# A change to a kernel

A Trainium2 kernel in raw Bass. Each change is traced through the code before it is run; then its result is given, and at the end why.

## The inputs

The reference program's inputs, by name, type and shape:

~~~text
x: float32 [16, 128, 256]
ctx_512: float32 [16, 128, 64]
g_xattn: float32 [2]
g_ffn: float32 [2]
L0_xattn_Wc: float32 [256, 256]
L0_xattn_bc: float32 [256]
L0_ffn_w_gate: float32 [256, 1024]
L0_ffn_w_up: float32 [256, 1024]
L0_ffn_w_down: float32 [1024, 256]
L1_ffn_gate_w: float32 [8, 256]
L1_ffn_gate_b: float32 [8]
L1_ffn_w1: bfloat16 [8, 176, 256]
L1_ffn_w2: bfloat16 [8, 256, 176]
L1_ffn_w3: bfloat16 [8, 176, 256]
L1_ffn_sw1: bfloat16 [176, 256]
L1_ffn_sw2: bfloat16 [256, 176]
L1_ffn_sw3: bfloat16 [176, 256]
~~~

## The kernel

This version passes the check below. Parts that the changes do not touch are left out, as marked.

~~~python
from contextlib import ExitStack
import numpy as np
import concourse.bass as bass
from concourse import mybir
ALU = mybir.AluOpType
ACT = mybir.ActivationFunctionType
F32 = mybir.dt.float32
F32R = mybir.dt.float32r
BF16 = mybir.dt.bfloat16
AX = mybir.AxisListType
def flamingo_block(nc, x, ctx_kv, ctx_t, g_x, g_f, wc_t, bc, w_up, w_down, gate_w_t, gate_b, w13, w2, out):
    B, T, D = x.shape
    C = ctx_kv.shape[2]
    P = 128
    assert T == P and D == 2 * P and C == 64
    KT = D // P
    G0, HD0 = 4, 16
    G1, HD1 = 8, 8
    HPG = 4
    BLK = 32
    ROW = BLK // 2
    I0 = w_down.shape[0]
    E = gate_b.shape[0]
    EI = 176
    I1 = (E + 1) * EI
    NT1 = -(-I1 // P)
    PAIR = 2 * EI
    EPS = 1e-5
    LEAD = 4
    NX = 6
    assert I0 == 8 * P and E == 8
    ctx = ExitStack()
    with ctx:
        def sb(name, shape, dt=F32):
            return ctx.enter_context(nc.sbuf_tensor(name, shape, dt))
        def sem(name):
            return ctx.enter_context(nc.semaphore(name))
        up_hi = sb("up_hi", [P, KT, 2 * I0], F32R)
        up_lo = sb("up_lo", [P, KT, 2 * I0], F32R)
        down_hi = sb("down_hi", [P, I0 // P, D], F32R)
        down_lo = sb("down_lo", [P, I0 // P, D], F32R)
        wc_hi = sb("wc_hi", [P, KT, D], F32R)
        wc_lo = sb("wc_lo", [P, KT, D], F32R)
        w13_r = sb("w13_r", [P, KT, 2 * I1 + E], F32R)
        gate_hi = w13_r[:, :, 2 * I1:2 * I1 + E]
        gate_lo = sb("gate_lo", [P, KT, E], F32R)
        w2_r = sb("w2_r", [P, NT1, D], F32R)
        gate_raw = sb("gate_raw", [P, KT, E])
        gb = sb("gb", [P, E])
        bcg = sb("bcg", [P, D])
        graw = sb("graw", [P, 4])
        tg = sb("tg", [P, 4])
        ident = sb("ident", [P, P])
        neg_half = sb("neg_half", [P, 1])
        half = sb("half", [P, E])
        tie = sb("tie", [P, 2, E, E], BF16)
        xr = [sb(f"xr_{s}", [P, D]) for s in range(NX)]
        v1 = [sb(f"v1_{b}", [P, G1, BLK]) for b in range(2)]
        cl = [sb(f"cl_{b}", [P, C]) for b in range(2)]
        x0 = [sb(f"x0_{b}", [P, D]) for b in range(2)]
        y = sb("y", [P, D])
        ct = [sb(f"ct_{b}", [P, C]) for b in range(2)]
        v0 = [sb(f"v0_{b}", [P, G0, BLK]) for b in range(2)]
        k0a = [sb(f"k0a_{s}", [P, G0, T], F32R) for s in range(2)]
        k0b = [sb(f"k0b_{s}", [P, G0, T], F32R) for s in range(2)]
        k1 = [sb(f"k1_{s}", [P, G1, T], F32R) for s in range(2)]
        a_stat = sb("a_stat", [P, 6])
        a_mv = sb("a_mv", [P, 2])
        a_ve = sb("a_ve", [P, 1])
        a_rs = sb("a_rs", [P, 1])
        a_xn = sb("a_xn", [P, D])
        q0a = sb("q0a", [P, HPG, G0, BLK])
        q0b = sb("q0b", [P, HPG, G0, BLK])
        q1 = sb("q1", [P, HPG, G1, BLK])
        mx = sb("mx", [P, 2, 4, HPG])
        mt = sb("mt", [2 * 4 * HPG, P], F32R)
        qt = [sb(f"qt{b}", [P, 2, HPG * T], F32R) for b in range(2)]
        pt = sb("pt", [P, G1, HPG * T])
        ot = sb("ot", [P, 2, HPG * T])
        rec = sb("rec", [P, HPG, G1])
        on = sb("on", [P, D])
        ao_hi = sb("ao_hi", [P, KT, P], F32R)
        ao_lo = sb("ao_lo", [P, KT, P], F32R)
        f_stat = sb("f_stat", [P, 6])
        f_mv = sb("f_mv", [P, 2])
        f_ve = sb("f_ve", [P, 1])
        f_rs = sb("f_rs", [P, 1])
        f_xn = sb("f_xn", [P, D])
        at_hi = [sb(f"at_hi{b}", [P, KT, P], F32R) for b in range(2)]
        at_lo = [sb(f"at_lo{b}", [P, KT, P], F32R) for b in range(2)]
        HW = NT1 * P
        work = sb("work", [P, 2 * HW + 2 * I0])
        hid = [work[:, HW * b:HW * (b + 1)] for b in range(2)]
        sg = [work[:, 2 * HW + I0 * b:2 * HW + I0 * (b + 1)] for b in range(2)]
        ht_hi = sb("ht_hi", [P, NT1, P], F32R)
        ht_lo = sb("ht_lo", [P, NT1, P], F32R)
        CH = 512
        NG = CH // 4
        pmax = sb("pmax", [P, 2, NG])
        pmin = sb("pmin", [P, 2, NG])
        lose = sb("lose", [P, 2, 2, NG], BF16)
        both = sb("both", [P, 2, NG], BF16)
        lead = sb("lead", [P, 2, NG], BF16)
        keep = sb("keep", [P, 2, CH], BF16)
        rt = sb("rt", [P, 10, E])
        cmp = sb("cmp", [P, 2, E, E], BF16)
        rank = sb("rank", [P, E])
        cw = [sb(f"cw{b}", [P, E]) for b in range(2)]
        half_bank = [[ctx.enter_context(nc.psum_tensor(f"bank{h}{b}", [P, 512], F32)) for b in range(2)]
                     for h in range(4)]
        QK, PV, UP, DOWN = half_bank
        kd0a = nc.dram_tensor("kd0a", (G0, 2, HD0, B * T), F32, kind="Internal").ap()
        kd0b = nc.dram_tensor("kd0b", (G0, HD0, B * T), F32, kind="Internal").ap()
        kd1 = nc.dram_tensor("kd1", (G1, 3, HD1, B * T), F32, kind="Internal").ap()
        names = """
        ld_kt ld_small ld_up ld_down ld_wc ld_w13 ld_w2 scratch_k0 scratch_k1
        c_mem c_sel c_oh c_tg c_hi c_kh c_kl c_lo c_vec c_late c_k1
        xb_done v0_done v1_done
        a_stats a_mvd a_veps a_rstd a_norm a_q_hi a_q_hi2 a_q_lo a_qt_ps a_qt_ps2 a_qt a_qt2
        a_m a_r a_mt_ps a_mt a_s a_e
        a_pv a_ot a_otT a_rec a_on a_onT a_aohi a_aolo a_proj a_out
        f_stats f_mvd f_veps f_rstd f_norm f_xt_ps f_at_hi f_at_lo
        f_g0 f_u0 f_g1 f_u1 f_sg0 f_sg1 f_h0 f_h1
        f_gx1 f_ux1 f_sgx1 f_hx1 f_gx2 f_ux2 f_sgx2 f_hx2 f_gx3 f_ux3 f_sgx3 f_hx3
        f_abs0 f_abs1 f_pairs0 f_pairs1 f_first0 f_first1 f_second0 f_second1 f_cmp0 f_cmp1 f_lead0 f_lead1 f_cmp2 f_cmp3 f_rank f_keep0 f_keep1 f_hm0 f_hm1
        f_sh f_lg f_sgs f_hs f_r2 f_r3 f_r4 f_r5 f_r6 f_r7 f_r8 f_r9 f_r11 f_cw
        f_t0 f_t1 f_t2 f_t3 f_th0 f_th1 f_th2 f_th3 f_tl0 f_tl1 f_tl2 f_tl3 f_y f_out
        """.split()
        S = {n: sem(n) for n in names}
        ld_x = [sem(f"ld_x{b}") for b in range(2)]
        ld_ct = [sem(f"ld_ct{b}") for b in range(2)]
        ld_m = [sem(f"ld_m{b}") for b in range(2)]
        ld_cl = [sem(f"ld_cl{b}") for b in range(2)]
        ld_k0 = [sem(f"ld_k0{s}") for s in range(2)]
        ld_k1 = [sem(f"ld_k1{s}") for s in range(2)]
        st_y = sem("st_y")
        def wait(eng, name, n):
            eng.wait_ge(S[name], n + 1)
        def wait_before(eng, name, n, back=1):
            if n >= back:
                eng.wait_ge(S[name], n + 1 - back)
        def wait_part(eng, name, n, k):
            eng.wait_ge(S[name], 8 * n + k)
        SLOT = 20000
        TIMES = {
            "Pool": {
                (0, 0): [-15000, -14999, -10496, -1576, -1575],
                (0, 1): [-12565, -12564, -9814, -5533],
                (1, 0): [18632],
                (1, 1): [11838],
                (2, 0): [31094, 31095, 47595, 49321, 50573],
                (2, 1): [30923, 30924, 37097, 37098, 37289, 37438, 37589, 41658, 43145],
                (3, 0): [55922, 56685, 56686],
                (3, 1): [50053],
                "one_hot_1": [-14199],
                "late_constants": [-7829],
                "load_w13": [45000],
                "load_w2": [22346],
            },
            "Act": {
                (0, 0): [-2525, -2524, 2141],
                (0, 1): [-2580, -1918, 1054, 1178],
                (1, 0): [11579, 16631, 18206, 20385, 21777, 22019, 24894, 29235],
                (1, 1): [11053, 16063, 19285, 22101, 22212, 22832, 24053, 24054, 25522, 25758, 27915, 28572],
                (2, 0): [42310, 50008, 53019, 56531, 58415],
                (2, 1): [42225, 47367, 51807, 53210, 55296, 56805],
                (3, 0): [59841, 63075, 66082],
                (3, 1): [57130, 58962, 65811, 68905, 71876, 72168, 73704],
                "prepare": [1023],
                "round_keys": [7257],
                "round_up": [12373],
                "round_down": [45546],
            },
            "PE": {
                (0, 0): [-3011, 3429, 4743, 6848, 8003],
                (0, 1): [-2825, -2824, 943, 1661, 3314, 5009, 6789, 7817, 8937, 9089],
                (1, 0): [13189, 13757, 15851, 17195, 20380, 22309, 26401, 27950, 30027, 30300],
                (1, 1): [11653, 16451, 17183, 19005, 21765, 23153, 25030, 25714, 26970, 28099, 28100, 29615],
                (2, 0): [41161, 44330, 45550, 47182, 49606, 49786, 51148, 52503, 53285, 53383],
                (2, 1): [41709, 44728, 45305, 47205, 51933, 52514, 55943, 55944],
                (3, 0): [57444, 60603, 67366, 67649, 68973, 70573, 70574],
                (3, 1): [56237, 56338, 56423, 56430, 56610, 56611, 57087, 58334, 58813, 61857, 69188, 69189, 69190, 69481, 70307, 71527, 73263, 73614, 74015, 74911, 74912, 75319],
            },
            "DVE": {
                (0, 0): [-11563, -7620, -4487, 4131, 4132, 5936, 6699],
                (0, 1): [-10872, -10304, -5612, 1702, 2714, 4412, 5234, 5848, 5996, 6545, 6594],
                (1, 0): [24794, 25487, 26361, 27863],
                (1, 1): [27084, 27101, 27102],
                (2, 0): [38110, 39630, 41077, 42741, 47418, 50295, 52454, 54534, 55792, 55935],
                (2, 1): [39758, 39759, 41391, 42853, 52941, 52942, 54016, 56072, 56828, 57736],
                (3, 0): [56744, 60881, 60882, 61611, 63012, 64710, 66503, 68783],
                (3, 1): [56711, 57292, 60659, 66279, 67064, 67323, 69162, 72755, 76036],
                "prepare": [-2515],
                "split_keys": [13618],
                "split_up": [22778],
                "split_down": [58931],
            },
        }
        units = [(0, i) for i in range(LEAD)]
        for i in range(B - LEAD):
            units += [(1, i), (0, LEAD + i)]
        units += [(1, i) for i in range(B - LEAD, B)]
        at = {u: n for n, u in enumerate(units)}
        def merge(name, halves, once=()):
            steps = []
            for n, (L, i) in enumerate(units):
                for h, half in enumerate(halves):
                    run = half(i, L)
                    next(run)
                    steps += [(SLOT * n + t, n, h, run) for t in TIMES[name][h, L]]
            steps += [(TIMES[name][part.__name__][0], -1, 0, part()) for part in once]
            for *_, run in sorted(steps, key=lambda s: s[:3]):
                next(run, None)
        def use(i):
            return i // 2 + 1
        kt_raw = pt[0:C, 4:8, :].rearrange("p g t -> p (g t)")
        kh, kl = (t[0:C, :, :].rearrange("p k n -> p (k n)") for t in (down_hi, down_lo))
        HEAD = 2 * T
        wc_raw = ot[:, 0, :].rearrange("p (k n) -> p k n", k=KT)
        up_raw = [work[:, 2 * I0 * k:2 * I0 * (k + 1)] for k in range(KT)]
        down_raw = pt[:, 4:8, :].rearrange("p g (k n) -> p (g k) n", n=D)
        block = ctx.enter_context(nc.Block())
        G = [G0, G1]
        HD = [HD0, HD1]
        @block.sync
        def _(sp):
            def load_x(i, s):
                sp.dma_start(x0[s][:, :], x[i]).then_inc(ld_x[s], 16)
            def load_ct(i, s):
                sp.dma_start(ct[s][:, :], ctx_kv[i]).then_inc(ld_ct[s], 16)
            def load_cl(i, s):
                sp.dma_start(cl[s][:, :], ctx_kv[i]).then_inc(ld_cl[s], 16)
            def first_k0(i, s, hi, lo):
                cols = slice(T * i, T * (i + 1))
                for g in range(G0):
                    rows = slice(HD0 * g, HD0 * (g + 1))
                    for r in (BLK * g, BLK * g + HD0):
                        sp.dma_start(k0a[s][r:r + HD0, g, :].bitcast(F32), hi[rows, cols]).then_inc(ld_k0[s], 16)
                    if lo is not None:
                        sp.dma_start(k0b[s][BLK * g:BLK * g + HD0, g, :].bitcast(F32), lo[rows, cols])\
                            .then_inc(ld_k0[s], 16)
            def load_k0(i, s):
                for g in range(G0):
                    sp.dma_start(k0a[s][BLK * g:BLK * (g + 1), g, :].bitcast(F32),
                                 kd0a[g].rearrange("a d (b t) -> (a d) b t", t=T)[:, i, :]).then_inc(ld_k0[s], 16)
                    sp.dma_start(k0b[s][BLK * g:BLK * g + HD0, g, :].bitcast(F32),
                                 kd0b[g].rearrange("d (b t) -> d b t", t=T)[:, i, :]).then_inc(ld_k0[s], 16)
            def load_k1(i, s):
                for g in range(G1):
                    r = BLK * (g % 4)
                    sp.dma_start(k1[s][r:r + 3 * HD1, g, :].bitcast(F32),
                                 kd1[g].rearrange("a d (b t) -> (a d) b t", t=T)[:, i, :]).then_inc(ld_k1[s], 16)
            sp.dma_start(kt_raw[:, 0:HEAD], ctx_t[:, 0:HEAD]).then_inc(S["ld_kt"], 16)
            load_x(0, 0)
            sp.dma_start(graw[:, 0:2], g_x.partition_broadcast(P)).then_inc(S["ld_small"], 16)
            sp.dma_start(graw[:, 2:4], g_f.partition_broadcast(P)).then_inc(S["ld_small"], 16)
            sp.dma_start(bcg[:, :], bc.partition_broadcast(P)).then_inc(S["ld_small"], 16)
            sp.dma_start(gb[:, :], gate_b.partition_broadcast(P)).then_inc(S["ld_small"], 16)
            sp.dma_start(gate_raw[:, :, :], gate_w_t.rearrange("(k p) e -> p k e", p=P)).then_inc(S["ld_small"], 16)
            sp.wait_ge(S["c_mem"], 9)
            sp.wait_ge(S["c_kh"], 1)
            first_k0(0, 0, kh.bitcast(F32), None)
            load_x(1, 1)
            load_ct(0, 0)
            load_ct(1, 1)
            for k in range(KT):
                sp.dma_start(up_raw[k], w_up[k * P:(k + 1) * P, :]).then_inc(S["ld_up"], 16)
            sp.wait_ge(S["c_kl"], 1)
            sp.wait_ge(S["c_oh"], 2)
            first_k0(1, 1, kh.bitcast(F32), kl.bitcast(F32))
            def stage_keys():
                sp.wait_ge(S["c_kh"], 2)
                for a in range(2):
                    sp.dma_start(kd0a[:, a], kh.bitcast(F32)).then_inc(S["scratch_k0"], 16)
                sp.wait_ge(S["c_kl"], 2)
                sp.dma_start(kd0b.rearrange("g d n -> (g d) n"), kl.bitcast(F32)).then_inc(S["scratch_k0"], 16)
                sp.wait_ge(S["scratch_k0"], 16 * 3)
            def stage_rest():
                sp.dma_start(down_raw, w_down.rearrange("(k p) n -> p k n", p=P)).then_inc(S["ld_down"], 16)
                for a, part in enumerate((kh, kh, kl)):
                    sp.dma_start(kd1[:, a], part.bitcast(F32)).then_inc(S["scratch_k1"], 16)
            def first_keys_1():
                for s in range(2):
                    load_cl(s, s)
                sp.wait_ge(S["c_k1"], 2)
                sp.wait_ge(S["scratch_k1"], 16 * 3)
                for s in range(2):
                    load_k1(s, s)
            def norm_read(L, i):
                if i + 2 < B and L == 0:
                    wait(sp, "a_norm", at[L, i])
                    wait(sp, "xb_done", i)
                    wait(sp, "v0_done", i)
                    load_x(i + 2, i % 2)
                    load_ct(i + 2, i % 2)
                elif i + 2 < B:
                    wait(sp, "v1_done", i)
                    load_cl(i + 2, i % 2)
            def keys_read(L, i):
                if i + 2 < B:
                    wait_part(sp, "a_s", at[L, i], 8)
                    if L == 0:
                        load_k0(i + 2, i % 2)
                    else:
                        load_k1(i + 2, i % 2)
            def maxima(L, i):
                if L == 1:
                    wait(sp, "a_mt", at[L, i])
                    b = at[L, i] % 2
                    for t in range(2):
                        rows = slice(HPG * 4 * t, HPG * 4 * (t + 1))
                        sp.dma_start(qt[b][3 * HD1:P:BLK, t, :].bitcast(F32), mt[rows, :].bitcast(F32))\
                            .then_inc(ld_m[i % 2], 16)
            def result(L, i):
                if L == 1:
                    wait(sp, "f_out", at[L, i])
                    sp.dma_start(out[i], y[:, :]).then_inc(st_y, 16)
            for t in range(len(units) + 3):
                for h, step in ((0, norm_read), (1, keys_read), (0, maxima), (3, result)):
                    if 0 <= t - h < len(units):
                        step(*units[t - h])
                if t == 0:
                    stage_keys()
                if t == 1:
                    stage_rest()
                if t == 2:
                    first_keys_1()
            sp.wait_ge(st_y, 16 * B)
        @block.gpsimd
        def _(pool):
            pool.memset(ident[:, :], 0.0).then_inc(S["c_mem"], 1)
            pool.memset(pt[:, 0, :], 0.0).then_inc(S["c_mem"], 1)
            pool.memset(q0a[:, :, :, :], 0.0).then_inc(S["c_mem"], 1)
            pool.memset(neg_half[:, :], -0.5).then_inc(S["c_mem"], 1)
            pool.wait_ge(S["c_mem"], 2)
            pool.affine_select(out=ident[:, :], in_=ident[:, :], compare_op=ALU.not_equal, fill=1.0,
                               base=0, pattern=[[-1, P]], channel_multiplier=1).then_inc(S["c_sel"], 1)
            def one_hot_rows(half_, row):
                v = pt[:, half_, :].rearrange("p (g t) -> p g t", g=4)
                return pool.affine_select(out=v, in_=v, compare_op=ALU.not_equal, fill=1.0, base=-row,
                                          pattern=[[-BLK, 4], [0, T]], channel_multiplier=1)
            one_hot_rows(0, HD0).then_inc(S["c_sel"], 1)
            for t in k0a:
                pool.memset(t[:, :, :].bitcast(F32), 0.0).then_inc(S["c_mem"], 1)
            pool.memset(q0b[:, :, :, :], 0.0).then_inc(S["c_mem"], 1)
            for t in v0:
                pool.memset(t[:, :, :], 0.0).then_inc(S["c_mem"], 1)
            pool.wait_ge(S["c_mem"], 9)
            for t in v0:
                pool.memset(t[:, :, HD0:HD0 + 1], 1.0).then_inc(S["c_sel"], 1)
            def one_hot_1():
                pool.memset(pt[:, 2, :], 0.0).then_inc(S["c_mem"], 1)
                pool.wait_ge(S["c_mem"], 10)
                one_hot_rows(2, 3 * HD1).then_inc(S["c_sel"], 1)
                yield
            def late_constants():
                pool.memset(q1[:, :, :, :], 0.0).then_inc(S["c_late"], 1)
                pool.memset(w2_r[:, NT1 - 1, :].bitcast(F32), 0.0).then_inc(S["c_late"], 1)
                for t in v1:
                    pool.memset(t[:, :, :], 0.0).then_inc(S["c_late"], 1)
                pool.memset(half[:, :], 0.5).then_inc(S["c_late"], 1)
                pool.memset(tie[:, :, :, :], 0.0).then_inc(S["c_late"], 1)
                pool.wait_ge(S["c_late"], 6)
                for t in v1:
                    for r in range(2):
                        pool.memset(t[:, 4 * r:4 * r + 4, ROW * r + HD1:ROW * r + HD1 + 1], 1.0)\
                            .then_inc(S["c_late"], 1)
                pool.affine_select(out=tie[:, 0], in_=tie[:, 0], compare_op=ALU.is_ge, fill=1.0,
                                   base=0, pattern=[[-1, E], [1, E]], channel_multiplier=0).then_inc(S["c_late"], 1)
                pool.affine_select(out=tie[:, 1], in_=tie[:, 1], compare_op=ALU.is_ge, fill=1.0,
                                   base=0, pattern=[[1, E], [-1, E]], channel_multiplier=0).then_inc(S["c_late"], 1)
                pool.wait_ge(S["c_late"], 12)
                yield
            def rstd(pre, n, mv, ve, rs):
                wait(pool, pre + "mvd", n)
                pool.tensor_scalar(ve[:, :], mv[:, 1:2], EPS, None, ALU.add).then_inc(S[pre + "veps"], 1)
                yield
                wait(pool, pre + "veps", n)
                pool.tensor_tensor(rs[:, :], ve[:, :], neg_half[:, :], ALU.pow).then_inc(S[pre + "rstd"], 1)
            def attention_1(i, L):
                yield
                n, b, c = at[L, i], at[L, i] % 2, i % 2
                yield from rstd("a_", n, a_mv, a_ve, a_rs)
# ... lines 384 to 390 left out
                if L == 0:
# ... lines 392 to 401 left out
                    pool.wait_ge(ld_ct[c], 16 * use(i))
                    pool.tensor_copy(v0[c][:, :, 0:HD0], ct[c][:, :].rearrange("p (g d) -> p g d", g=G0))\
                        .then_inc(S["v0_done"], 1)
                else:
                    if i >= 2:
                        wait(pool, "a_pv", at[1, i - 2])
                    pool.wait_ge(ld_cl[c], 16 * use(i))
                    cv = cl[c][:, :].rearrange("p (g d) -> p g d", g=G1)
                    for r in range(2):
                        last = pool.tensor_copy(v1[c][:, 4 * r:4 * r + 4, ROW * r:ROW * r + HD1],
                                                cv[:, 4 * r:4 * r + 4, :])
                    last.then_inc(S["v1_done"], 1)
            def attention_2(i, L):
                yield
                n, b, c = at[L, i], at[L, i] % 2, i % 2
            def losers_and_leads(c, i):
                wait(pool, f"f_first{c}", i)
                pool.tensor_scalar(lose[:, :, 1, :], lose[:, :, 0, :], -1.0, 1.0, ALU.mult, ALU.add)\
                    .then_inc(S[f"f_second{c}"], 1)
                yield
                wait(pool, f"f_cmp{c}", i)
                pool.tensor_tensor(lead[:, 0, :], both[:, 0, :], both[:, 1, :], ALU.subtract)
                pool.tensor_tensor(lead[:, 1, :], both[:, 1, :], both[:, 0, :], ALU.subtract)\
                    .then_inc(S[f"f_lead{c}"], 1)
            def drop(c, i, b):
                wait(pool, f"f_keep{c}", i)
                h = hid[b][:, CH * c:CH * (c + 1)]
                pool.tensor_tensor(h, h, keep[:, c, :], ALU.mult).then_inc(S[f"f_hm{c}"], 1)
            def ffn_1(i, L):
                yield
                n, b, c = at[L, i], at[L, i] % 2, i % 2
                yield from rstd("f_", n, f_mv, f_ve, f_rs)
                if L == 0:
                    yield
                    yield from losers_and_leads(0, i)
                    yield
                    drop(0, i, b)
                if L == 1:
                    yield
                    wait(pool, "f_r2", i)
                    pool.tensor_scalar(rt[:, 2, :], rt[:, 1, :], 1.0, None, ALU.add).then_inc(S["f_r3"], 1)
                    yield
                    wait(pool, "f_r3", i)
                    pool.tensor_scalar(rt[:, 4, :], rt[:, 2, :], -1.0, None, ALU.add).then_inc(S["f_r5"], 1)
                    yield
                    wait(pool, "f_r5", i)
                    pool.tensor_tensor(rt[:, 5, :], rt[:, 1, :], rt[:, 4, :], ALU.subtract).then_inc(S["f_r6"], 1)
                    yield
                    wait(pool, "f_r6", i)
                    pool.tensor_tensor(rt[:, 6, :], rt[:, 5, :], rt[:, 7, :], ALU.add).then_inc(S["f_r9"], 1)
                    yield
                    wait(pool, "f_r4", i)
                    wait(pool, "f_r9", i)
                    pool.tensor_tensor(rt[:, 6, :], rt[:, 6, :], rt[:, 3, :], ALU.add).then_inc(S["f_r7"], 1)
                    yield
                    wait(pool, "f_r7", i)
                    pool.tensor_tensor(rt[:, 8, :], rt[:, 6, :], half[:, :], ALU.pow).then_inc(S["f_r8"], 1)
                    yield
                    wait(pool, "f_r8", i)
                    pool.tensor_tensor(rt[:, 9, :], rt[:, 8, :], gb[:, :], ALU.add).then_inc(S["f_r11"], 1)
            def ffn_2(i, L):
                yield
                n, b, c = at[L, i], at[L, i] % 2, i % 2
                if L == 0:
                    yield from losers_and_leads(1, i)
                    yield
                    drop(1, i, b)
            def load_w13():
                pool.wait_ge(S["ld_up"], 16 * KT)
                pool.dma_start(w13_r[:, :, 0:2 * I1], w13.rearrange("(k p) n -> p k n", p=P)).then_inc(S["ld_w13"], 16)
                yield
            def load_w2():
                full = (NT1 - 1) * P
                pool.wait_ge(S["c_late"], 2)
                pool.dma_start(w2_r[:, 0:NT1 - 1, :], w2[0:full].rearrange("(k p) n -> p k n", p=P))\
                    .then_inc(S["ld_w2"], 16)
                pool.dma_start(w2_r[0:I1 - full, NT1 - 1, :], w2[full:I1]).then_inc(S["ld_w2"], 16)
                yield
            merge("Pool", (attention_1, attention_2, ffn_1, ffn_2), (one_hot_1, late_constants, load_w13, load_w2))
        @block.scalar
        def _(act):
            act.dma_start(wc_raw, wc_t.rearrange("(k p) n -> p k n", p=P)).then_inc(S["ld_wc"], 16)
            act.wait_ge(S["ld_kt"], 16)
            act.activation(kh[:, 0:HEAD], kt_raw[:, 0:HEAD], ACT.Copy).then_inc(S["c_kh"], 1)
            act.dma_start(kt_raw[:, HEAD:], ctx_t[:, HEAD:]).then_inc(S["ld_kt"], 16)
            act.wait_ge(S["c_kl"], 1)
            act.wait_ge(S["c_oh"], 1)
            for g in range(G0):
                act.dma_start(k0b[0][BLK * g:BLK * g + HD0, g, :].bitcast(F32),
                              kl[HD0 * g:HD0 * (g + 1), 0:T].bitcast(F32)).then_inc(ld_k0[0], 16)
            def prepare():
                act.wait_ge(S["ld_small"], 16 * 5)
                act.activation(tg[:, :], graw[:, :], ACT.Tanh).then_inc(S["c_tg"], 1)
                act.activation(gate_hi, gate_raw[:, :, :], ACT.Copy).then_inc(S["c_hi"], 1)
                act.wait_ge(S["ld_wc"], 16)
                act.activation(wc_hi[:, :, :], wc_raw, ACT.Copy).then_inc(S["c_hi"], 1)
                yield
            def round_keys():
                act.wait_ge(S["ld_kt"], 16 * 2)
                act.activation(kh[:, HEAD:], kt_raw[:, HEAD:], ACT.Copy).then_inc(S["c_kh"], 1)
                yield
            def round_up():
                act.wait_ge(S["ld_up"], 16 * KT)
                for k in range(KT):
                    act.activation(up_hi[:, k, :], up_raw[k], ACT.Copy).then_inc(S["c_hi"], 1)
                yield
            def round_down():
                act.wait_ge(S["scratch_k1"], 16 * 3)
                for s in range(2):
                    act.wait_ge(ld_k0[s], 16 * 3 * G0)
                act.wait_ge(S["ld_down"], 16)
                act.activation(down_hi[:, :, :], down_raw, ACT.Copy).then_inc(S["c_hi"], 1)
                yield
            def attention_1(i, L):
                yield
                n, b, c = at[L, i], at[L, i] % 2, i % 2
                d = HD[L]
                wait(act, "a_norm", n)
                xv = a_xn[:, :].rearrange("p (g j d) -> p j g d", g=G[L], j=HPG)
                if i:
                    wait(act, "a_mt_ps" if L == 0 else "a_qt_ps2", at[0, i - 1] if L == 0 else i - 1)
                if L == 0:
                    act.activation(q0a[:, :, :, 0:d].bitcast(F32R), xv, ACT.Copy).then_inc(S["a_q_hi"], 1)
                    yield
                    act.activation(q0b[:, :, :, 0:d].bitcast(F32R), xv, ACT.Copy).then_inc(S["a_q_hi2"], 1)
                else:
                    if i == 0:
                        act.wait_ge(S["c_late"], 12)
                    act.activation(q1[:, :, :, 0:d].bitcast(F32R), xv, ACT.Copy).then_inc(S["a_q_hi"], 1)
                    yield
                    act.activation(q1[:, :, :, 2 * d:3 * d].bitcast(F32R), xv, ACT.Copy).then_inc(S["a_q_hi2"], 1)
                yield
                wait(act, "a_qt_ps", n)
                act.activation(qt[b][:, 0, :], QK[0][:, :], ACT.Copy).then_inc(S["a_qt"], 1)
                if L == 1:
                    yield
                    wait(act, "a_qt_ps2", i)
                    act.activation(qt[b][:, 1, :], QK[1][:, :], ACT.Copy).then_inc(S["a_qt2"], 1)
            def attention_2(i, L):
                yield
                n, b, c = at[L, i], at[L, i] % 2, i % 2
                yield
                wait(act, "a_mt_ps", n)
                if L == 0:
                    act.activation(qt[b][:, 1, :], PV[0][:, :], ACT.Copy).then_inc(S["a_mt"], 1)
                else:
                    act.activation(mt[:, :], PV[0][0:2 * 4 * HPG, 0:P], ACT.Copy).then_inc(S["a_mt"], 1)
                step = 8 // G[L]
                for g in range(G[L]):
                    yield
                    wait_part(act, "a_s", n, step * (g + 1))
                    act.activation(pt[:, g, :], PV[g % 2][:, :], ACT.Exp, scale=float(HD[L]) ** -0.5)\
                       .then_inc(S["a_e"], step)
                yield
                wait(act, "a_pv", n)
                act.activation(ot[:, 0, :], PV[0][:, :], ACT.Copy).then_inc(S["a_ot"], 1)
                yield
                if L == 0:
                    wait(act, "a_onT", i)
                    act.activation(ao_hi[:, :, :], PV[0][:, 0:D].rearrange("p (k t) -> p k t", k=KT), ACT.Copy)\
                       .then_inc(S["a_aohi"], 1)
            def ffn_1(i, L):
                yield
                n, b, c = at[L, i], at[L, i] % 2, i % 2
                wait(act, "f_xt_ps", n)
                act.activation(at_hi[b][:, :, :], UP[0][:, 0:D].rearrange("p (k t) -> p k t", k=KT), ACT.Copy)\
                   .then_inc(S["f_at_hi"], 1)
                if L == 0:
                    for c in range(2):
                        yield
                        wait(act, f"f_g{c}", i if c else n)
                        act.activation(sg[b][:, CH * c:CH * (c + 1)], UP[0][:, :], ACT.Silu)\
                           .then_inc(S[f"f_sg{c}"], 1)
                        yield
                        wait(act, f"f_h{c}", i if c else n)
                        act.activation(sg[b][:, CH * c:CH * (c + 1)], hid[b][:, CH * c:CH * (c + 1)], ACT.Abs)\
                           .then_inc(S[f"f_abs{c}"], 1)
                else:
                    yield
                    wait(act, "f_sh", i)
                    act.activation(rt[:, 0, :], UP[0][:, PAIR:PAIR + E], ACT.Abs)
                    act.activation(rt[:, 7, :], UP[0][:, PAIR:PAIR + E], ACT.Relu).then_inc(S["f_lg"], 1)
                    yield
                    wait(act, "f_lg", i)
                    act.activation(rt[:, 1, :], rt[:, 0, :], ACT.Exp, scale=-1.0).then_inc(S["f_r2"], 1)
                    yield
                    wait(act, "f_r3", i)
                    act.activation(rt[:, 3, :], rt[:, 2, :], ACT.Ln).then_inc(S["f_r4"], 1)
# ... lines 590 to 594 left out
                    act.activation(sg[b][:, 0:PAIR], UP[0][:, 0:PAIR], ACT.Silu).then_inc(S["f_sg0"], 1)
            def hidden_t(n, t, b, cols):
                wait(act, f"f_t{t}", n)
                act.activation(ht_hi[:, 4 * t:4 * t + cols // P, :],
                               DOWN[b][:, 0:cols].rearrange("p (k t) -> p k t", t=P), ACT.Copy)\
                   .then_inc(S[f"f_th{t}"], 1)
            def ffn_2(i, L):
# ... lines 602 to 622 left out
        def _(pe):
            pe.wait_ge(S["c_sel"], 4)
            pe.wait_ge(S["c_mem"], 9)
            def product(o, a_hi, a_lo, w_hi, w_lo, first, last, free=False):
                pe.matmul(o, a_hi, w_hi, start=first, stop=False, skip_group_check=free)
                if w_lo is not None:
                    pe.matmul(o, a_hi, w_lo, start=False, stop=False, skip_group_check=free)
                return pe.matmul(o, a_lo, w_hi, start=False, stop=last, skip_group_check=free)
            def turn(o, src, count):
                for k in range(count):
                    last = pe.transpose(o[:, P * k:P * (k + 1)], src(k), ident[:, :])
                return last
            def attention_1(i, L):
# ... lines 636 to 653 left out
                def k_count(L, i):
                    return 16 * 8 * use(i) + (16 * 4 if L == 0 else 0)
                k_ = (k0a if L == 0 else k1)[c]
                order = [(j, t) for t in range(tiles) for j in range(HPG)]
                for m, (j, t) in enumerate(order):
                    yield
                    if m == 0:
                        pe.wait_ge((ld_k0 if L == 0 else ld_k1)[c], k_count(L, i))
                        wait(pe, "a_qt", n)
                        if L == 1:
# ... lines 664 to 669 left out
            def attention_2(i, L):
# ... lines 671 to 682 left out
                for g in range(G[L]):
# ... lines 684 to 691 left out
                    if L == 0:
                        pe.matmul(o, k0a[c][:, g, :], qt[b][:, 0, :], start=True, stop=False)
                        last = pe.matmul(o, k0b[c][:, g, :], qt[b][:, 1, :], start=False, stop=True)
                    else:
                        last = pe.matmul(o, k1[c][:, g, :], qt[b][:, g // 4, :], start=True, stop=True)
# ... lines 697 to 701 left out
                for t in range(tiles):
                    if t:
                        yield
                    for g in range(4):
                        last = pe.matmul(PV[0][BLK * g:BLK * (g + 1), :], vv[:, 4 * t + g, :], pt[:, 4 * t + g, :],
                                         start=t == 0, stop=t == tiles - 1, skip_group_check=True)
                last.then_inc(S["a_pv"], 1)
# ... lines 709 to 727 left out
            def gate_or_up(o, b, q, off, name):
                for k in range(KT):
                    if k:
                        yield
                    w = w13_r[:, k, 2 * PAIR * q + off:2 * PAIR * q + off + PAIR]
                    last = product(o[:, 0:PAIR], at_hi[b][:, k, :], at_lo[b][:, k, :], w, None, k == 0, k == KT - 1)
                last.then_inc(S[name + ("0" if q == 0 else f"x{q}")], 1)
            def ffn_1(i, L):
                yield
                n, b, c = at[L, i], at[L, i] % 2, i % 2
                if i == 0:
# ... lines 739 to 741 left out
                    else:
                        pe.wait_ge(S["ld_w13"], 16)
                if n:
                    before, j = units[n - 1]
# ... lines 746 to 752 left out
                if L == 0:
                    for c in range(2):
# ... lines 755 to 758 left out
                        for b_, off, name in ((0, 0, "f_g"), (1, I0, "f_u")):
# ... lines 760 to 763 left out
                            for k in range(KT):
                                if k:
                                    yield
                                w = slice(off + CH * c, off + CH * (c + 1))
                                last = product(UP[b_][:, :], at_hi[b][:, k, :], at_lo[b][:, k, :],
                                               up_hi[:, k, w], up_lo[:, k, w], k == 0, k == KT - 1)
# ... lines 770 to 791 left out
            def ffn_2(i, L):
                yield
                n, b, c = at[L, i], at[L, i] % 2, i % 2
                if i == 0:
# ... lines 796 to 798 left out
                    else:
                        pe.wait_ge(S["ld_w2"], 32)
                def down(ks, w_hi, w_lo, first, last_):
                    for k in ks:
                        last = product(DOWN[1][:, 0:D], ht_hi[:, k, :], ht_lo[:, k, :], w_hi[:, k, :],
                                       None if w_lo is None else w_lo[:, k, :], k == first, k == last_)
                    return last
# ... lines 806 to 828 left out
                    def turn_hidden(t, b_, count, m):
                        turn(DOWN[b_], lambda k: hid[b][:, CH * t + P * k:CH * t + P * (k + 1)], count)\
                            .then_inc(S[f"f_t{t}"], 1)
# ... lines 832 to 874 left out
        def _(dve):
            dve.wait_ge(S["c_sel"], 2)
            for s in range(2):
                dve.tensor_copy(k0b[s][:, :, :], pt[:, 0, :].rearrange("p (g t) -> p g t", g=4)).then_inc(S["c_oh"], 1)
            dve.wait_ge(S["c_kh"], 1)
            dve.tensor_tensor(kl[:, 0:HEAD], kt_raw[:, 0:HEAD], kh[:, 0:HEAD].bitcast(F32), ALU.subtract)\
               .then_inc(S["c_kl"], 1)
            def prepare():
# ... lines 883 to 896 left out
            def split_keys():
                dve.wait_ge(S["c_kh"], 2)
                dve.tensor_tensor(kl[:, HEAD:], kt_raw[:, HEAD:], kh[:, HEAD:].bitcast(F32), ALU.subtract)\
                   .then_inc(S["c_kl"], 1)
                yield
            def split_up():
                for k in range(KT):
                    dve.wait_ge(S["c_hi"], 3 + k)
                    dve.tensor_tensor(up_lo[:, k, :], up_raw[k], up_hi[:, k, :].bitcast(F32), ALU.subtract)\
                       .then_inc(S["c_lo"], 1)
                dve.wait_ge(S["c_lo"], 4)
                for b in range(2):
                    dve.memset(hid[b][:, I1:HW], 0.0).then_inc(S["c_vec"], 1)
                yield
            def split_down():
                dve.wait_ge(S["c_hi"], 5)
                dve.tensor_tensor(down_lo[:, :, :], down_raw, down_hi[:, :, :].bitcast(F32), ALU.subtract)\
                   .then_inc(S["c_lo"], 1)
                yield
            def norm(pre, n, src, stat, mv, rs, xn):
                dve.bn_stats(stat[:, :], src[:, :]).then_inc(S[pre + "stats"], 1)
                yield
                wait(dve, pre + "stats", n)
                dve.bn_aggr(mv[:, :], stat[:, :]).then_inc(S[pre + "mvd"], 1)
            def norm_apply(pre, n, src, mv, rs, xn):
                wait(dve, pre + "rstd", n)
                dve.tensor_scalar(xn[:, :], src[:, :], mv[:, 0:1], rs[:, :], ALU.subtract, ALU.mult)\
                   .then_inc(S[pre + "norm"], 1)
            def attention_1(i, L):
# ... lines 926 to 939 left out
                order = [(j, t) for t in range(G[L] // 4) for j in range(HPG)]
                for m, (j, t) in enumerate(order):
                    yield
                    wait_part(dve, "a_m", n, step * (m + 1))
                    if L == 0:
                        o = q0b[:, j, :, HD0:HD0 + 1].rearrange("p g o -> p (g o)")
                    else:
                        o = mx[:, t, :, j]
# ... lines 948 to 982 left out
            def expert_pair(o, b, q, m, x=""):
                wait(dve, f"f_sg{x}{q}", m)
                wait(dve, f"f_u{x}{q}", m)
                for k in range(2):
                    e = 2 * q + k
                    r = PAIR * (q % 2) + EI * k
                    last = dve.scalar_tensor_tensor(
                        out=hid[b][:, EI * e:EI * (e + 1)], in0=o[:, EI * k:EI * (k + 1)],
                        scalar=cw[b][:, e:e + 1], in1=sg[b][:, r:r + EI], op0=ALU.mult, op1=ALU.mult)
                last.then_inc(S[f"f_h{x}{q}"], 1)
            def compare(c, n, i, b):
                cols = slice(CH * c, CH * (c + 1))
                if c:
                    wait(dve, "f_keep0", i)
                else:
                    wait_before(dve, "f_keep1", i)
                wait(dve, f"f_abs{c}", i)
                a = sg[b][:, cols].rearrange("p (a e n) -> p a e n", a=2, e=2)
                dve.tensor_tensor(lose[:, :, 0, :], a[:, :, 0, :], a[:, :, 1, :], ALU.is_lt)\
                   .then_inc(S[f"f_first{c}"], 1)
# ... lines 1003 to 1011 left out
            def choose(c, i):
                wait(dve, f"f_lead{c}", i)
                dve.tensor_tensor(keep[:, c, :].rearrange("p (a e n) -> p a e n", a=2, e=2),
                                  lead[:, :, :].unsqueeze(2).broadcast_to([P, 2, 2, NG]), lose[:, :, :, :],
                                  ALU.is_ge).then_inc(S[f"f_keep{c}"], 1)
            def ffn_1(i, L):
# ... lines 1018 to 1028 left out
                if L == 0:
                    for c in range(2):
                        yield
                        cols = slice(CH * c, CH * (c + 1))
                        wait(dve, f"f_sg{c}", i if c else n)
                        wait(dve, f"f_u{c}", i if c else n)
                        dve.tensor_tensor(hid[b][:, cols], UP[1][:, :], sg[b][:, cols], ALU.mult)\
                           .then_inc(S[f"f_h{c}"], 1)
                        if c == 0:
# ... lines 1038 to 1041 left out
                else:
# ... lines 1043 to 1067 left out
                    expert_pair(UP[1], b, 0, n)
            def hidden_t(n, t, b, cols):
                wait(dve, f"f_th{t}", n)
                r = slice(4 * t, 4 * t + cols // P)
                dve.tensor_tensor(ht_lo[:, r, :], DOWN[b][:, 0:cols].rearrange("p (k t) -> p k t", t=P),
                                  ht_hi[:, r, :].bitcast(F32), ALU.subtract).then_inc(S[f"f_tl{t}"], 1)
            def ffn_2(i, L):
# ... lines 1075 to 1106 left out
_IN = ["x", "ctx_kv", "ctx_t", "g_x", "g_f", "wc_t", "bc", "w_up", "w_down", "gate_w_t", "gate_b", "w13", "w2"]
def kernel(x, ctx_512, g_xattn, g_ffn, L0_xattn_Wc, L0_xattn_bc, L0_ffn_w_gate, L0_ffn_w_up, L0_ffn_w_down,
# ... lines 1109 to 1111 left out
    E, EI, D = L1_ffn_w1.shape
# ... lines 1113 to 1117 left out
    def by_place(w, axis):
        n = w.shape[axis]
        order = np.arange(n).reshape(n // 512, 128, 4).transpose(0, 2, 1).reshape(-1)
        return np.take(w, order, axis=axis)
# ... lines 1122 to 1130 left out
    args = [nc.dram_tensor(f"in_{k}", arrays[f"in_{k}"].shape, mybir.dt.from_np(arrays[f"in_{k}"].dtype),
                           kind="ExternalInput").ap() for k in _IN]
    out = nc.dram_tensor("out", arrays["in_x"].shape, F32, kind="ExternalOutput").ap()
    flamingo_block(nc, *args, out)
    return run_bass_kernel_spmd(nc, [arrays], core_ids=[0]).results[0]["out"]
~~~

## The check

Each version is built for the chip and then run in the instruction-level simulator with its race detector on. The run must end, and the outputs must be finite and agree with the reference within bounds. A version can fail by a data race, a semaphore race, a deadlock, NaN or inf, wrong values, a read of memory that it has not written, or a refusal by the build. The simulator fills memory that was never written with NaN and refuses most reads of bytes that still belong to an earlier tile.

## Change 1, to the kernel above

~~~diff
--- before.py
+++ after.py
@@ -109,11 +109,9 @@
         half_bank = [[ctx.enter_context(nc.psum_tensor(f"bank{h}{b}", [P, 512], F32)) for b in range(2)]
                      for h in range(4)]
         QK, PV, UP, DOWN = half_bank
-        kd0a = nc.dram_tensor("kd0a", (G0, 2, HD0, B * T), F32, kind="Internal").ap()
-        kd0b = nc.dram_tensor("kd0b", (G0, HD0, B * T), F32, kind="Internal").ap()
-        kd1 = nc.dram_tensor("kd1", (G1, 3, HD1, B * T), F32, kind="Internal").ap()
+        kd = nc.dram_tensor("kd", (3, C, B * T), F32, kind="Internal").ap()
         names = """
-        ld_kt ld_small ld_up ld_down ld_wc ld_w13 ld_w2 scratch_k0 scratch_k1
+        ld_kt ld_small ld_up ld_down ld_wc ld_w13 ld_w2 scratch_k0
         c_mem c_sel c_oh c_tg c_hi c_kh c_kl c_lo c_vec c_late c_k1
         xb_done v0_done v1_done
         a_stats a_mvd a_veps a_rstd a_norm a_q_hi a_q_hi2 a_q_lo a_qt_ps a_qt_ps2 a_qt a_qt2
@@ -241,15 +239,14 @@
                             .then_inc(ld_k0[s], 16)
             def load_k0(i, s):
                 for g in range(G0):
-                    sp.dma_start(k0a[s][BLK * g:BLK * (g + 1), g, :].bitcast(F32),
-                                 kd0a[g].rearrange("a d (b t) -> (a d) b t", t=T)[:, i, :]).then_inc(ld_k0[s], 16)
-                    sp.dma_start(k0b[s][BLK * g:BLK * g + HD0, g, :].bitcast(F32),
-                                 kd0b[g].rearrange("d (b t) -> d b t", t=T)[:, i, :]).then_inc(ld_k0[s], 16)
+                    keys = kd[:, HD0 * g:HD0 * (g + 1), :].rearrange("a d (b t) -> a d b t", t=T)[:, :, i, :]
+                    sp.dma_start(k0a[s][BLK * g:BLK * (g + 1), g, :].bitcast(F32), keys[0:2]).then_inc(ld_k0[s], 16)
+                    sp.dma_start(k0b[s][BLK * g:BLK * g + HD0, g, :].bitcast(F32), keys[2]).then_inc(ld_k0[s], 16)
             def load_k1(i, s):
                 for g in range(G1):
                     r = BLK * (g % 4)
                     sp.dma_start(k1[s][r:r + 3 * HD1, g, :].bitcast(F32),
-                                 kd1[g].rearrange("a d (b t) -> (a d) b t", t=T)[:, i, :]).then_inc(ld_k1[s], 16)
+                                 kd[:, HD1 * g:HD1 * (g + 1), :].rearrange("a d (b t) -> a d b t", t=T)[:, :, i, :]).then_inc(ld_k1[s], 16)
             sp.dma_start(kt_raw[:, 0:HEAD], ctx_t[:, 0:HEAD]).then_inc(S["ld_kt"], 16)
             load_x(0, 0)
             sp.dma_start(graw[:, 0:2], g_x.partition_broadcast(P)).then_inc(S["ld_small"], 16)
@@ -268,22 +265,22 @@
             sp.wait_ge(S["c_kl"], 1)
             sp.wait_ge(S["c_oh"], 2)
             first_k0(1, 1, kh.bitcast(F32), kl.bitcast(F32))
+            def stage_k0(cols):
+                for a, part in enumerate((kh, kh, kl)):
+                    sp.dma_start(kd[a, :, cols], part[:, cols].bitcast(F32)).then_inc(S["scratch_k0"], 16)
             def stage_keys():
                 sp.wait_ge(S["c_kh"], 2)
-                for a in range(2):
-                    sp.dma_start(kd0a[:, a], kh.bitcast(F32)).then_inc(S["scratch_k0"], 16)
                 sp.wait_ge(S["c_kl"], 2)
-                sp.dma_start(kd0b.rearrange("g d n -> (g d) n"), kl.bitcast(F32)).then_inc(S["scratch_k0"], 16)
+                stage_k0(slice(HEAD, 2 * HEAD))
                 sp.wait_ge(S["scratch_k0"], 16 * 3)
             def stage_rest():
+                stage_k0(slice(2 * HEAD, B * T))
                 sp.dma_start(down_raw, w_down.rearrange("(k p) n -> p k n", p=P)).then_inc(S["ld_down"], 16)
-                for a, part in enumerate((kh, kh, kl)):
-                    sp.dma_start(kd1[:, a], part.bitcast(F32)).then_inc(S["scratch_k1"], 16)
             def first_keys_1():
                 for s in range(2):
                     load_cl(s, s)
                 sp.wait_ge(S["c_k1"], 2)
-                sp.wait_ge(S["scratch_k1"], 16 * 3)
+                sp.wait_ge(S["scratch_k0"], 16 * 6)
                 for s in range(2):
                     load_k1(s, s)
             def norm_read(L, i):
@@ -300,6 +297,8 @@
                 if i + 2 < B:
                     wait_part(sp, "a_s", at[L, i], 8)
                     if L == 0:
+                        if i == 2:
+                            sp.wait_ge(S["scratch_k0"], 16 * 6)
                         load_k0(i + 2, i % 2)
                     else:
                         load_k1(i + 2, i % 2)
@@ -506,7 +505,7 @@
                     act.activation(up_hi[:, k, :], up_raw[k], ACT.Copy).then_inc(S["c_hi"], 1)
                 yield
             def round_down():
-                act.wait_ge(S["scratch_k1"], 16 * 3)
+                act.wait_ge(S["scratch_k0"], 16 * 6)
                 for s in range(2):
                     act.wait_ge(ld_k0[s], 16 * 3 * G0)
                 act.wait_ge(S["ld_down"], 16)
~~~

### Trace

1. The diff, in order.
   - DRAM scratch: `kd0a`, `kd0b` and `kd1` go; one `kd` of shape (3, C, B*T) comes.
   - Names: `scratch_k1` goes.
   - `load_k0`: reads `keys[0:2]` and `keys[2]` cut from `kd`, into `k0a` and `k0b`.
   - `load_k1`: reads `kd[:, HD1*g:HD1*(g+1), :]` at sample i, into `k1`.
   - `stage_k0(cols)`: new, three DMAs of kh, kh, kl into `kd[a, :, cols]`, each adding 16 to `scratch_k0`.
   - `stage_keys`: stages columns HEAD to 2*HEAD, then waits for 48.
   - `stage_rest`: stages columns 2*HEAD to B*T ahead of the `down_raw` load; the `kd1` stores go.
   - `first_keys_1`: waits for `scratch_k0` at 96.
   - `keys_read`: a wait for 96 at L == 0, i == 2.
   - `round_down`: waits for `scratch_k0` at 96.

2. Sizes. `kt_raw` is `pt[0:C, 4:8, :]` flattened, 4 * 512 = 2048 columns. `act.dma_start(kt_raw[:, HEAD:], ctx_t[:, HEAD:])` must match `ctx_t` with B*T columns, so B*T = 2048 and B = 16. HEAD = 256. Sample i owns columns 128i to 128i+127. `kd` is 3 x 64 x 2048.

3. Is any use of a removed name left? `scratch_k1` was waited for in `first_keys_1` and in `round_down`; both lines now name `scratch_k0`. The old drams were named only in the two loaders and the two staging functions. The left-out lines of `flamingo_block` belong to ACT, PE, DVE and Pool bodies, and `S` would hold no such key if one waited there; every printed use is converted.

4. Are the new DMA operands acceptable? `load_k1` has destination [24, 128] and source [3, 8, 128]. `load_k0` has [32, 128] from [2, 16, 128]. The passing stores paired `kd1[:, a]` of shape [8, 8, 2048] with `part` of shape [64, 2048], so shapes of unequal rank with equal counts in row order were built before. The SBUF side keeps its partitions in dim 0, which is what the Trainium skill's DMA rules demand; the split dims lie on the DRAM side, where they are plain strides. The last dim is contiguous. Element order is a, then d, then t, so row 8a+d of a k1 group gets part a, dimension d, exactly as `(a d)` gave. The same holds for k0a with 16a+d. Layout agrees.

5. Semaphore values on `scratch_k0`. At t = 0, three DMAs of 16 take it to 48, and SP waits for 48 before going on, so no later increment is outstanding then. At t = 1, three more take it to 96. Waits at 96 need all six in full, and the first three are already complete. The Trainium skill on DMA warns that two DMAs sharing a semaphore can fill each other's count for an intermediate value; 96 is the total, so no intermediate reading is used. Counts are sound.

6. Does layer 0 read landed keys? SP order: t = 0 stage 48. At t = 1 `keys_read` for unit 0 calls `load_k0(2, 0)`, columns 256 to 383, staged and waited for. Then `stage_rest` issues columns 512 to 2047. At t = 2 unit 1 loads sample 3, columns 384 to 511, also covered by the 48. Then `first_keys_1` waits for 96. At t = 3 unit 2 has i = 2 and loads sample 4, columns 512 to 639, after the 96 wait. Last: i = 13 loads sample 15, columns 1920 to 2047. The writes of `stage_rest` and the reads of samples 2 and 3 touch different bytes. Samples 0 and 1 of layer 0 come straight from kh and kl, by `first_k0` and, for the kl of sample 0, by ACT's four DMAs. Layer 0 is complete.

7. Are kh and kl overwritten too early? They alias `down_hi` and `down_lo`. `round_down` on ACT waits for 96, hence for every staging read, and for `ld_k0` at 192 in each slot: slot 0 gets 8 DMAs from SP and 4 from ACT, slot 1 gets 12 from SP, 12 * 16 = 192. `split_down` waits for `c_hi` at 5, which counts the two of `prepare`, two of `round_up` and the one after `down_hi`. So the overwrites are ordered. The `down_raw` load covers `kt_raw`, whose readers ended by `c_kh` 2 and `c_kl` 2, waited for in `stage_keys`. Could ACT and SP block each other? SP's waits at 48 and 96 depend only on its own DMAs, already issued. No cycle appears.

8. What does layer 1 read, and who wrote it? `first_keys_1` runs `for s in range(2): load_k1(s, s)`. For s = 0, each g from 0 to 7 reads `kd[:, 8g:8g+8, 0:128]`; for s = 1, `kd[:, 8g:8g+8, 128:256]`. Writers of `kd`: `stage_k0(slice(HEAD, 2 * HEAD))` writes columns 256 to 511, and `stage_k0(slice(2 * HEAD, B * T))` writes 512 to 2047. The union is 256 to 2047.

9. Can columns 0 to 255 be written elsewhere? `first_k0` and, for the kl of sample 0, ACT's four DMAs move them from kh and kl to `k0a` and `k0b`, never to DRAM. The old code stored `part` whole, 0 to 2047, into `kd1`, which served samples 0 and 1 of layer 1. `kd` is a new name, the SP program is printed whole, and the diff touches no left-out line, so no hidden writer exists. The 96 wait orders the DMAs that exist but supplies no bytes for these columns.

10. Follow it. All 16 DMAs of the two `load_k1` calls read scratch that nothing wrote, 3 * 64 * 256 elements in all. Under the stated simulator those bytes are NaN, they land in `k1[0]` and `k1[1]`, and `pe.matmul(o, k1[c][:, g, :], ...)` for units (1, 0) and (1, 1) would spread them into scores, Exp and `out[0]`, `out[1]`. From i = 2 on layer 1 reads columns 256 and up, which are staged. The `c_k1` zeroing, or whatever else the left-out lines write there, concerns k1 itself, and its rows r to r+23 are overwritten by the load.

11. Weighing. Naming, shapes, counts, aliasing and layer 0's loads hold. The one fault is certain on every schedule: the first `load_k1` is expected to read never-written DRAM at the start of layer 1. It is met first as the read itself; if the simulator lets the DMA copy the fill silently, the same fault would show as NaN downstream. The forecast is a read of unwritten memory.

Verdict before the run: it reads memory that it has not written, or goes out of bounds (chance of passing: 3 in 100).

### Result

The version produced NaN or inf.

~~~text
NonfiniteError: kd has 3072 nan elements, 100%
~~~

## Trying a fix

Steps 8 to 10 found this fault. The message's 3072 nan elements of `kd`, 100%, match one `load_k1` DMA, 3 * 8 * 128, in columns 0 to 255. A repair can store these columns; widening the first slice in `stage_keys` does so without changing any count.

~~~diff
--- before.py
+++ after.py
@@ -272,5 +272,5 @@
                 sp.wait_ge(S["c_kh"], 2)
                 sp.wait_ge(S["c_kl"], 2)
-                stage_k0(slice(HEAD, 2 * HEAD))
+                stage_k0(slice(0, 2 * HEAD))
                 sp.wait_ge(S["scratch_k0"], 16 * 3)
             def stage_rest():
~~~

The two staging calls now cover columns 0 to 2047, and `first_keys_1` waits for 96 before its loads. The waits on `c_kh` and `c_kl` cover both halves of the keys, and `round_down` still holds off the overwrite. DMA and semaphore counts stay the same. The remaining risk is a later fault that the NaN stop hid, such as a race reported on the shared `kd`; the byte ranges in flight together are disjoint. Chance of passing: 90 in 100.

The patched version passed the check.

The pass confirms that columns 0 to 255 were the missing ones; the patched version was not run on a chip. The patch cures the fault and adds no wait. It gives up the narrowed first slice: `stage_keys` again stores these columns before its 48 wait, rather than leaving them for later. They could instead be stored in `stage_rest`, with the waits for `16 * 6` in `first_keys_1` and `round_down` raised to `16 * 9`. The third wait for `16 * 6`, in `keys_read`, comes after the one in `first_keys_1` in SP's order, so it could stay.

## Why change 1 failed

The check's description says that memory never written holds NaN. A semaphore wait supplies no bytes. Before the change, `kd1[:, a]` received each part whole, so every sample of layer 1 found its keys there. A chip would be harmed as well: by the code, samples 0 and 1 of layer 1 would take whatever the scratch held as keys.

The trace in hindsight. Steps 8 and 9 decided it, and both hold. The trace forecast a read of unwritten memory and kept NaN only as a fallback seen downstream; the check reported NaN or inf, at the read of `kd` itself. So step 11's forecast of the kind of failure, repeated in the verdict, missed. Recounted and correct: 192 on `ld_k0` in both slots, 5 on `c_hi`, 48 and 96 on `scratch_k0`, and 3 * 64 * 256 elements in the 16 loads. The patched version keeps all these counts.

Step 10's "`c_k1` zeroing" rests on left-out lines, since no printed line increments `c_k1`. Its spread through scores and Exp was not run, as the check stopped at `kd`. The first result answers step 4's question: the load with unequal ranks built.

To carry over. When several scratch buffers are merged into one and its stores are cut into column ranges, add up the ranges and compare them with every reader's columns, including a second reader whose first samples the other path takes from elsewhere. A raised semaphore count proves only that the issued stores landed.
